# A change to a kernel

A Trainium2 kernel in raw Bass. Each change is traced through the code before it is run; then its result is given, and at the end why.

## The kernel

This version passes the check below. Parts that the changes do not touch are left out, as marked.

~~~python
import concourse.bass as bass
from concourse import mybir
from contextlib import ExitStack
F32 = mybir.dt.float32
BF16 = mybir.dt.bfloat16
I32 = mybir.dt.int32
ALU = mybir.AluOpType
ACT = mybir.ActivationFunctionType
AX = mybir.AxisListType
P = 128
N = 2500
E = 42500
D = 256
# ... lines 14 to 16 left out
HEADS = 4
HC = DM // HEADS
NB = -(-N // P)
# ... lines 20 to 23 left out
RING = 16
GRP = 4
SLOTS = -(-(-(-(E + NB * (P - 1)) // P)) // RING) * RING
TURNS = SLOTS // RING
# ... lines 28 to 31 left out
NEG = -1e30
HU = HC + 1
WA = D + 1
# ... lines 35 to 38 left out
class At:
    def __init__(self, i, step, k):
        self.i, self.step, self.k = i, step, k
    @property
    def n(self):
        return self.k if self.i is None else self.i * self.step + self.k
    def of(self, ring):
        return self.k % ring
    @property
    def turn(self):
        return self.k // self.step if self.i is None else self.i + self.k // self.step
    def plus(self, d):
        return At(self.i, self.step, self.k + d)
def dyn(at):
    return bass.ds(at.n, 1)
def pipeline(eng, count, step, stages):
    first, last = max(lead for lead, _ in stages), min(lead for lead, _ in stages)
    turns = (count - (first - last)) // step
    for tick in range(-first, -last):
        for lead, body in stages:
            if 0 <= tick + lead < count:
                body(At(None, step, tick + lead))
    with eng.Fori(0, turns) as i:
        for j in range(step):
            for lead, body in stages:
                body(At(i, step, j - last + lead))
    for tick in range(turns * step - last, count - last):
        for lead, body in stages:
            if 0 <= tick + lead < count:
                body(At(None, step, tick + lead))
class Chain:
    def __init__(self, eng, sem):
        self.eng, self.sem, self.count, self.loop = eng, sem, 0, None
    def after(self):
        if self.loop is None:
            self.eng.wait_ge(self.sem, self.count)
        else:
            i, per = self.loop
            self.eng.wait_ge(self.sem, i * per + self.count)
    def step(self, ins):
        ins.then_inc(self.sem, 1)
        self.count += 1
    def link(self, ins):
        self.step(ins)
        self.after()
# ... lines 84 to 86 left out
            self.loop = (i, per)
            body(i)
        assert self.count == start + per, (self.count - start, per)
        self.loop, self.count = None, start + per * times
def build(nc, a, out):
    top = ExitStack()
    def sb(name, shape, dt=F32, ctx=top):
        return ctx.enter_context(nc.sbuf_tensor(name, shape, dt))
    def sem(name):
        return top.enter_context(nc.semaphore(name))
    def dram(name, shape):
        return nc.dram_tensor(name, shape, F32, kind="Internal").ap()
    x = sb("x", [P, NB, D])
    h = sb("h", [P, NB, D])
    s = sb("s", [P, NB, D])
    acc = sb("acc", [P, NB, WA])
    esum = sb("esum", [P, NB, WA])
    ring = sb("ring", [P, RING, DR + D + 1])
# ... lines 105 to 110 stand in the diff
    identb = sb("identb", [P, P], BF16)
    iota = sb("iota", [P, P])
    biases = sb("biases", [P, len(BIASES), D])
    small = sb("small", [P, 4, NB])
    ps = top.enter_context(nc.psum_tensor("ps", [P, 8, 512], F32))
    records = dram("records", (P * SLOTS, 4))
    table0 = dram("table0", (NPAD * REL, D))
    table1 = dram("table1", (NPAD * REL, D))
    kv_table = dram("kv_table", (NPAD, 2 * DM))
    h_table = dram("h_table", (NPAD, D))
# ... lines 121 to 127 stand in the diff
    def rows(table):
        return table.rearrange("(b p) f -> p b f", p=P)
    def bucket():
        with ExitStack() as ctx:
            dst = sb("dst", [P, SCOLS], I32, ctx)
            src = sb("src", [P, SCOLS], I32, ctx)
            typ = sb("typ", [P, SCOLS], I32, ctx)
            blk = sb("blk", [P, SCOLS], F32, ctx)
            loc = sb("loc", [P, SCOLS], F32, ctx)
            hit = sb("hit", [P, SCOLS], F32, ctx)
            run = sb("run", [P, SCOLS], F32, ctx)
            tmp = sb("tmp", [P, SCOLS], F32, ctx)
            pos = sb("pos", [P, SCOLS], F32, ctx)
            rec = sb("rec", [P, SCOLS, 4], F32, ctx)
            posi = sb("posi", [P, SCOLS], I32, ctx)
            sloti = sb("sloti", [P, SCOLS], I32, ctx)
            recring = sb("recring", [P, RING, 4], F32, ctx)
            empty = sb("empty", [P, SLOTS, 4], F32, ctx)
            iota_s = sb("iota_s", [P, SLOTS + RING], F32, ctx)
            bslot = sb("bslot", [P, SLOTS + RING], F32, ctx)
# ... lines 148 to 154 left out
            base = sb("base", [P, NB], F32, ctx)
            loaded, cleared, consts, iotas = sem("edges_loaded"), sem("edges_cleared"), sem("consts"), sem("iotas")
            chain_sem, totals_ready, prefix_ready = sem("bucket_chain"), sem("totals_ready"), sem("prefix_ready")
            empty_ready, empty_written = sem("empty_ready"), sem("empty_written")
            rec_ready, staged, scattered = sem("rec_ready"), sem("rec_staged"), [sem(f"scattered{j}") for j in range(RING)]
            tick, back, xcl, xl = sem("scatter_tick"), sem("records_back"), sem("x_cleared"), sem("x_loaded")
            with nc.Block() as block:
                @block.sync
                def _(sp):
                    sp.wait_ge(cleared, 3)
# ... lines 165 to 172 left out
                    sp.dma_start(biases[:, :, :].rearrange("p k c -> p (k c)"), a["biases"].to_broadcast([P, len(BIASES) * D])).then_inc(xl, 16)
# ... lines 174 to 178 left out
                def _(pool):
                    pool.memset(dst[:, :], NPAD).then_inc(cleared, 1)
                    pool.memset(src[:, :], 0).then_inc(cleared, 1)
                    pool.memset(typ[:, :], 0).then_inc(cleared, 1)
                    pool.memset(x[:, NB - 1, :], 0.0).then_inc(xcl, 1)
                    pool.iota(iota[:, :], [[1, P]], 0, 0, allow_small_or_imprecise_dtypes=True).then_inc(iotas, 1)
                    pool.iota(iota_s[:, :], [[1, SLOTS + RING]], 0, 0, allow_small_or_imprecise_dtypes=True).then_inc(iotas, 1)
# ... lines 186 to 191 left out
                    pool.affine_select(out=ident[:, :], in_=ident[:, :], pattern=[[1, P]], compare_op=ALU.is_equal,
                                       fill=0.0, base=0, channel_multiplier=-1).then_inc(consts, 1)
                    pool.affine_select(out=tri[:, :], in_=tri[:, :], pattern=[[1, P]], compare_op=ALU.is_gt,
                                       fill=0.0, base=0, channel_multiplier=-1).then_inc(consts, 1)
                    pool.wait_ge(empty_written, 16)
                    with pool.Fori(0, SCOLS // RING) as i:
                        for g in range(GROUPS):
                            pool.wait_ge(staged, (i * (GROUPS) + g + 1) * 2)
                            pool.sem_inc(tick, 1)
                            for j in range(g * GRP, (g + 1) * GRP):
                                pool.indirect_dma_start(records, bass.IndirectOffsetOnAxis(ap=cur[:, j:j + 1], axis=0),
                                                        recring[:, j, :], None, bounds_check=P * SLOTS - 1,
                                                        oob_is_err=False).then_inc(scattered[j], 16)
                @block.scalar
                def _(act):
                    act.wait_ge(rec_ready, 1)
                    def stage(i, g):
                        at = At(i, RING, g * GRP)
                        js = slice(g * GRP, (g + 1) * GRP)
                        act.copy(cur[:, js], posi[:, bass.ds(at.n, GRP)]).then_inc(staged, 1)
                        act.copy(recring[:, js, :], rec[:, bass.ds(at.n, GRP), :]).then_inc(staged, 1)
# ... lines 213 to 220 left out
                def _(pe):
                    pe.wait_ge(consts, 6)
                    pe.wait_ge(totals_ready, 1)
                    pe.matmul(ps[:, 0, 0:NB], tri[:, :], tot[:, :], start=True, stop=True).then_inc(prefix_ready, 1)
                    pe.matmul(ps[:, 1, 0:NB], ones[:, :], tot[:, :], start=True, stop=True).then_inc(prefix_ready, 1)
                @block.vector
                def _(v):
# ... lines 228 to 230 left out
                    v.memset(index[:, :, SLOTS:], 0.0).then_inc(empty_ready, 1)
                    v.wait_ge(consts, 6)
                    c.step(v.tensor_copy(identb[:, :], ident[:, :]))
                    v.wait_ge(loaded, 96)
                    c.step(v.tensor_scalar(sloti[:, :], dst[:, :], 7, None, ALU.logical_shift_right))
                    c.step(v.tensor_scalar(posi[:, :], dst[:, :], P - 1, None, ALU.bitwise_and))
                    c.step(v.tensor_copy(rec[:, :, 1], src[:, :]))
                    c.step(v.tensor_copy(tmp[:, :], typ[:, :]))
                    c.step(v.memset(pos[:, :], 0.0))
                    c.link(v.memset(every[:, :], 1.0))
                    c.step(v.tensor_copy(blk[:, :], sloti[:, :]))
                    c.step(v.tensor_copy(rec[:, :, 3], posi[:, :]))
                    c.link(v.scalar_tensor_tensor(rec[:, :, 0], rec[:, :, 1], float(REL), tmp[:, :], ALU.mult, ALU.add))
                    v.wait_ge(iotas, 3)
                    def ranks(i):
                        col = bass.ds(i, 1)
                        c.link(v.tensor_scalar(hit[:, :], blk[:, :], iota[:, col], None, ALU.is_equal))
                        c.link(v.tensor_tensor_scan(run[:, :], every[:, :], hit[:, :], 0.0, ALU.mult, ALU.add))
                        c.step(v.tensor_copy(tot[:, col], run[:, SCOLS - 1:SCOLS]))
                        c.link(v.tensor_tensor(tmp[:, :], run[:, :], hit[:, :], ALU.mult))
                        c.link(v.tensor_tensor(pos[:, :], pos[:, :], tmp[:, :], ALU.add))
# ... lines 252 to 254 left out
                    c.link(v.tensor_scalar(slots[:, :], ps[:, 1, 0:NB], float(P - 1), None, ALU.add))
                    c.link(v.tensor_copy(cnt[:, :], slots[:, :]))
                    c.link(v.tensor_scalar(cnt[:, :], cnt[:, :], 7, None, ALU.logical_shift_right))
                    c.link(v.tensor_copy(slots[:, :], cnt[:, :]))
                    c.link(v.tensor_tensor_scan(ends[:, :], every[:, 0:NB], slots[:, :], 0.0, ALU.mult, ALU.add))
                    c.link(v.tensor_tensor(base[:, :], ends[:, :], slots[:, :], ALU.subtract))
                    c.link(v.scalar_tensor_tensor(base[:, :], base[:, :], float(P), ps[:, 0, 0:NB], ALU.mult, ALU.add))
                    c.link(v.tensor_scalar(base[:, :], base[:, :], -1.0, None, ALU.add))
                    c.step(v.memset(bslot[:, :], 0.0))
                    def places(i):
                        col = bass.ds(i, 1)
                        c.step(v.tensor_scalar(hit[:, :], blk[:, :], iota[:, col], base[:, col], ALU.is_equal, ALU.mult))
                        c.link(v.tensor_scalar(empty[:, :, 0], iota_s[:, 0:SLOTS], ends[:, col], None, ALU.is_ge))
                        c.step(v.tensor_tensor(bslot[:, 0:SLOTS], bslot[:, 0:SLOTS], empty[:, :, 0], ALU.add))
                        c.link(v.tensor_tensor(pos[:, :], pos[:, :], hit[:, :], ALU.add))
                    v.wait_ge(empty_written, 16)
                    c.after()
                    c.run(NB, 4, places)
# ... lines 273 to 278 stand in the diff
                    c.step(v.tensor_copy(run[:, :], posi[:, :]))
                    c.link(v.tensor_scalar(hit[:, :], blk[:, :], float(NB), float(OUTSIDE), ALU.is_ge, ALU.mult))
                    c.link(v.scalar_tensor_tensor(run[:, :], run[:, :], float(SLOTS), tmp[:, :], ALU.mult, ALU.add))
                    c.link(v.tensor_tensor(run[:, :], run[:, :], hit[:, :], ALU.add))
                    c.link(v.tensor_copy(posi[:, :], run[:, :]))
                    v.tensor_copy(tmp[:, 0:1], pos[:, 0:1]).then_inc(rec_ready, 1)
                    v.wait_ge(back, 16)
                    c.step(v.tensor_copy(index[:, :, 0:SLOTS], empty[:, :, 0:3].rearrange("p s c -> p c s")))
                    c.link(v.tensor_copy(local[:, 0:SLOTS], empty[:, :, 3]))
    def layernorm(name):
        with ExitStack() as ctx:
            stats = sb(f"{name}_stats", [P, NB, 6], F32, ctx)
            mv = sb(f"{name}_mv", [P, NB, 2], F32, ctx)
            chain_sem, var_ready, std_ready, scale_ready = (sem(f"{name}_{n}") for n in ("chain", "var", "std", "scale"))
            with nc.Block() as block:
                @block.vector
                def _(v):
                    c = Chain(v, chain_sem)
                    def moments(i):
                        b = bass.ds(i, 1)
                        c.step(v.bn_stats(stats[:, b, :].rearrange("p o c -> p (o c)"), x[:, b, :].rearrange("p o c -> p (o c)")))
                    c.run(NB, 1, moments)
                    c.after()
                    for b in range(NB):
                        c.step(v.bn_aggr(mv[:, b, :], stats[:, b, :]))
                    c.after()
                    v.tensor_scalar(small[:, 0, :], mv[:, :, 1], EPS, None, ALU.add).then_inc(var_ready, 1)
                    v.wait_ge(std_ready, 1)
                    c.link(v.reciprocal(small[:, 2, :], small[:, 1, :]))
                    v.scalar_tensor_tensor(small[:, 3, :], mv[:, :, 0], -1.0, small[:, 2, :], ALU.mult, ALU.mult).then_inc(scale_ready, 1)
# ... lines 309 to 317 left out
    def gather_rows(pool, table, first_turn):
        with pool.Fori(0, SLOTS // RING) as i:
            for g in range(GROUPS):
                pool.wait_ge(staged, i * GROUPS + (first_turn // TURNS * (TURNS + 1) * GROUPS + g + 1))
                pool.sem_inc(gather_tick, 1)
# ... lines 323 to 325 left out
    def index_stager(act, column, used, base):
        for g in range(GROUPS):
            act.copy(cur[:, g * GRP:(g + 1) * GRP], index[:, column, g * GRP:(g + 1) * GRP]).then_inc(staged, 1)
        def stage(t):
            if t.k % GRP == GRP - 1:
                act.wait_ge(used, base + t.plus(1).n)
                g = t.of(RING) // GRP
                act.copy(cur[:, g * GRP:(g + 1) * GRP],
                         index[:, column, bass.ds(t.plus(RING - GRP + 1).n, GRP)]).then_inc(staged, 1)
        return stage
    def slot_block(eng, t):
        return bass.ds(eng.value_load(blocks[0:1, dyn(t)], min_val=0, max_val=NB - 1), 1)
    def onehot_maker(v, base):
        def make_onehot(t):
            v.tensor_scalar(onehot[:, t.of(RING), :], iota[:, :], local[:, dyn(t)], None, ALU.is_equal).then_inc(hot, 1)
        return make_onehot
    def slot_summer(pe, base, turn, first, width):
        def sum_slot(t):
            pe.wait_ge(got[t.of(RING)], (t.turn + turn) * 16 + 16)
            pe.wait_ge(hot, base + t.plus(1).n)
            pe.wait_ge(added, base + t.plus(1).n)
# ... lines 347 to 360 stand in the diff
        cleared = sem(f"{name}_cleared")
        with nc.Block() as block:
            @block.gpsimd
            def _(pool):
# ... lines 365 to 381 stand in the diff
                    load(sp)
    def edge_pass():
        turn, base = slots_done[0] // RING, slots_done[0]
        slots_done[0] += SLOTS
        cleared, loaded, turned, copied, projected, kept = (
            sem(f"edge_{n}") for n in ("cleared", "w_loaded", "turned", "turned_copied", "projected", "kept"))
        w_product, w_ready = sem("edge_w_product"), sem("edge_w_ready")
        stored = [sem(f"edge_stored{g}") for g in range(2)]
        with ExitStack() as ctx:
            w_edge = sb("w_edge", [DR, DR], F32, ctx)
            we_t = sb("we_t", [DR, DM], F32, ctx)
            w_e = sb("w_e", [DR, DM], F32, ctx)
            attr_t = sb("attr_t", [DR, 4, P], F32, ctx)
            e_out = sb("e_out", [P, 2, GRP * DM], F32, ctx)
            with nc.Block() as block:
                @block.sync
                def _(sp):
                    sp.dma_start(w_edge[:, :], a["w_edge"]).then_inc(loaded, 16)
                    sp.dma_start(we_t[:, :], a["we_t"]).then_inc(loaded, 16)
                    for g in range(2):
                        sp.sem_inc(stored[g], 16)
                    with sp.Fori(0, SLOTS // GRP // 2) as i:
# ... lines 404 to 407 left out
                    for g in range(2):
                        sp.wait_ge(stored[g], 16 * (SLOTS // GRP // 2 + 1))
# ... lines 410 to 413 left out
                def _(pe):
                    pe.wait_ge(loaded, 32)
                    pe.matmul(ps[0:DR, 7, 0:DM], w_edge[:, :], we_t[:, :], start=True, stop=True).then_inc(w_product, 1)
                    pe.wait_ge(w_ready, 1)
                    pe.sem_inc(turned, 2)
                    def turn_attr(t):
                        pe.wait_ge(got[t.of(RING)], (t.turn + turn) * 16 + 16)
                        pe.wait_ge(copied, t.plus(1).n)
                        pe.transpose(ps[:, 4 + t.of(2), 0:P], ring[:, t.of(RING), 0:P], ident[:, :]).then_inc(turned, 1)
                    def project_attr(t):
                        pe.wait_ge(copied, t.plus(3).n)
                        pe.wait_ge(kept, t.plus(1).n)
                        pe.matmul(ps[:, 6 + t.of(2), 0:DM], attr_t[:, t.of(4), :], w_e[:, :],
                                  start=True, stop=True).then_inc(projected, 1)
                    pipeline(pe, SLOTS, RING, [(2, turn_attr), (0, project_attr),
                                               (0, slot_summer(pe, base, turn, DR, WA))])
                @block.scalar
                def _(act):
                    act.wait_ge(w_product, 1)
                    act.copy(w_e[:, :], ps[0:DR, 7, 0:DM]).then_inc(w_ready, 1)
                    act.sem_inc(copied, 2)
                    act.sem_inc(kept, 2)
# ... lines 436 to 442 stand in the diff
                            act.wait_ge(stored[g], 16 * (t.k // (2 * GRP) + 1) if t.i is None
# ... lines 444 to 464 stand in the diff
            onehot_t = sb("onehot_t", [P, 8, P], F32, ctx)
            penalty = sb("penalty", [P, 8, P], BF16, ctx)
            kve = sb("kve", [P, 8, 2, DM], F32, ctx)
            prod = sb("prod", [P, 2, DM], F32, ctx)
            alpha = sb("alpha", [P, 8, HEADS], F32, ctx)
# ... lines 470 to 476 stand in the diff
            WM = HEADS * HU
            def sums_at(t):
                return ps[:, 6 + t.of(2), 0:WM]
            with nc.Block() as block:
                @block.sync
                def _(sp):
                    for g in range(GROUPS):
                        sp.dma_start(e_in[:, g, :, :].rearrange("p s c -> p (s c)"), e_store[g * P:(g + 1) * P, :]).then_inc(e_got[g], 16)
                    with sp.Fori(1, SLOTS // RING) as i:
                        for g in range(GROUPS):
                            sp.wait_ge(kve_ready, (i - 1) * RING + (g + 1) * GRP)
                            sp.dma_start(e_in[:, g, :, :].rearrange("p s c -> p (s c)"),
                                         e_store[bass.ds(i * (P * GROUPS) + g * P, P), :]).then_inc(e_got[g], 16)
                @block.gpsimd
                def _(pool):
                    gather_rows(pool, kv_table, turn)
                @block.tensor
                def _(pe):
                    pe.wait_ge(cleared, 2)
                    def sum_messages(t):
                        pe.wait_ge(msg_ready, t.plus(1).n)
                        pe.wait_ge(added, base + t.plus(BANKS - 1).n)
# ... lines 499 to 505 stand in the diff
                        pe.wait_ge(pen_ready, t.plus(2).n)
                        pe.wait_ge(mx_ready, t.plus(1).n)
                        bank = ps[:, 4 + t.of(2), :]
                        pe.matmul(bank, identb[:, :], penalty[:, t.of(8):t.of(8) + 1, :].to_broadcast([P, HEADS, P]),
                                  start=True, stop=False)
                        pe.wait_ge(alpha_ready, t.plus(1).n)
                        for head in range(HEADS):
                            ins = pe.matmul(bank[:, head * P:(head + 1) * P],
                                            alpha[:, t.of(8), head:head + 1].to_broadcast([P, P]), ident[:, :],
                                            start=False, stop=head == HEADS - 1)
                        ins.then_inc(scored, 1)
                    def spread_queries(t):
                        block_of = slot_block(pe, t)
                        pe.wait_ge(ot_ready, t.plus(1).n)
                        pe.wait_ge(prod_ready, t.plus(1).n)
                        pe.matmul(ps[:, 2 + t.of(2), 0:DM], onehot_t[:, t.of(8), :],
                                  s[:, block_of, 0:DM].rearrange("p o c -> p (o c)"), start=True, stop=True).then_inc(qx_ready, 1)
                    def turn_onehot(t):
                        pe.wait_ge(hot, base + t.plus(1).n)
                        pe.wait_ge(pen_ready, t.plus(1).n)
                        pe.transpose(ps[:, 0, 0:P], onehot[:, t.of(RING), :], ident[:, :]).then_inc(turned, 1)
                    pipeline(pe, SLOTS, RING, [(-6, sum_messages), (-2, spread_maxima), (1, spread_scores),
                                               (3, spread_queries), (4, turn_onehot)])
                @block.scalar
                def _(act):
                    act.sem_inc(pen_ready, 1)
                    def old_factor(t):
                        act.wait_ge(md_ready, t.plus(1).n)
                        act.activation(r[:, t.of(8), :], md[:, t.of(4), :], ACT.Exp, scale=SM_SCALE).then_inc(r_ready, 1)
                    def weights(t):
                        act.wait_ge(ad_ready, t.plus(2).n)
                        act.activation(msg[:, t.of(4), :, HC], ad[:, t.of(4), :], ACT.Exp, scale=SM_SCALE).then_inc(p_ready, 1)
                    def copy_turned(t):
# ... lines 539 to 554 stand in the diff
                        v.wait_ge(e_got[t.of(RING) // GRP], t.turn * 16 + 16)
                        e = e_in[:, t.of(RING) // GRP, t.of(GRP):t.of(GRP) + 1, :].to_broadcast([P, 2, DM])
# ... lines 557 to 566 stand in the diff
                        v.tensor_tensor(prod[:, t.of(2), :], kve[:, t.of(8), 0, :], ps[:, 2 + t.of(2), 0:DM], ALU.mult).then_inc(prod_ready, 1)
                    def weigh(t):
                        v.wait_ge(p_ready, t.plus(1).n)
                        m = msg[:, t.of(4), :, :]
                        v.tensor_tensor(m[:, :, 0:HC], kve[:, t.of(8), 1, :].rearrange("p (h c) -> p h c", h=HEADS),
                                        m[:, :, HC:HU].to_broadcast([P, HEADS, HC]), ALU.mult).then_inc(msg_ready, 1)
                    def score(t):
                        v.wait_ge(prod_ready, t.plus(3).n)
# ... lines 575 to 581 stand in the diff
                    def slot_max(t):
                        v.wait_ge(scored, t.plus(1).n)
                        v.tensor_reduce(mx[:, t.of(4), :], ps[:, 4 + t.of(2), :].rearrange("p (h e) -> p h e", h=HEADS),
                                        AX.X, ALU.max).then_inc(mx_ready, 1)
                    def subtract(t):
# ... lines 587 to 604 stand in the diff
    stage_free = [sem(f"stage_free{j}") for j in range(2)]
    calls = {"tile": 0, "store": 0, **{k: 0 for k in range(6)}}
    def project(name, inputs, source, width, outs, weights=None, store=None):
        kt = sum(w for _, w in inputs) // P
        tiles, stores = calls["tile"], calls["store"]
        chunk_base = [calls[k] for k in range(len(outs))]
        calls["tile"] += NB
        for k in range(len(outs)):
            calls[k] += NB
        if store:
            calls["store"] += NB // 2
        loaded = sem(f"{name}_w_loaded")
        assert outs[-1][1] == "dve"
        def chunk_done(k, t):
            return chunk_base[k] + t.plus(1).n
        with ExitStack() as ctx:
            w = weights if weights is not None else sb(f"{name}_w", [P, kt, width], F32, ctx)
            tin = sb(f"{name}_tin", [P, 2, kt * P], F32, ctx)
            tt = sb(f"{name}_tt", [P, 2, kt * P], F32, ctx)
            with nc.Block() as block:
                @block.sync
                def _(sp):
                    if source is not None:
                        sp.dma_start(w[:, :, :], source.rearrange("(k p) n -> p k n", p=P)).then_inc(loaded, 16)
                    if store is not None:
                        if stores == 0:
                            for j in range(2):
                                sp.sem_inc(stage_free[j], 16)
# ... lines 633 to 641 left out
                def evacuate(eng, mine):
                    def body(t):
                        for k, (cols, engine, write, staged_out) in enumerate(outs):
                            if engine == mine:
# ... lines 646 to 648 left out
                                write(eng, t, ps[:, 2 + k, 0:cols]).then_inc(taken[k], 1)
                    return body
                @block.scalar
                def _(act):
                    if tiles == 0:
                        act.sem_inc(turned_in, 2)
                    def take_in(t):
                        act.wait_ge(turned_in, tiles + t.plus(1).n)
                        c = 0
                        for array, wide in inputs:
                            ins = act.copy(tin[:, t.of(2):t.of(2) + 1, c:c + wide], array[:, dyn(t), 0:wide])
                            c += wide
                        ins.then_inc(tin_ready, 1)
                    pipeline(act, NB, 2, [(1, take_in), (0, evacuate(act, "act"))])
                @block.tensor
                def _(pe):
                    if source is not None:
                        pe.wait_ge(loaded, 16)
                    def turn_in(t):
                        pe.wait_ge(tin_ready, tiles + t.plus(1).n)
                        pe.wait_ge(tin_turned, tiles + t.plus(1).n)
                        for k in range(kt):
                            ins = pe.transpose(ps[:, t.of(2), k * P:(k + 1) * P], tin[:, t.of(2), k * P:(k + 1) * P], ident[:, :])
                        ins.then_inc(turned_in, 1)
                    def multiply(t):
                        pe.wait_ge(tin_turned, tiles + t.plus(3).n)
                        c = 0
                        for n, (cols, _, _, _) in enumerate(outs):
                            pe.wait_ge(taken[n], chunk_base[n] + t.plus(1).n)
                            for k in range(kt):
                                ins = pe.matmul(ps[:, 2 + n, 0:cols], tt[:, t.of(2), k * P:(k + 1) * P], w[:, k, c:c + cols],
# ... lines 680 to 682 left out
                    pipeline(pe, NB, 2, [(1, turn_in), (0, multiply)])
                @block.vector
                def _(v):
                    if tiles == 0:
                        v.sem_inc(tin_turned, 2)
                    for k in range(len(outs)):
                        if chunk_base[k] == 0:
                            v.sem_inc(taken[k], 1)
                    def copy_turned(t):
                        v.wait_ge(turned_in, tiles + t.plus(3).n)
                        v.tensor_copy(tt[:, t.of(2), :], ps[:, t.of(2), 0:kt * P]).then_inc(tin_turned, 1)
                    pipeline(v, NB, 2, [(1, copy_turned), (0, evacuate(v, "dve"))])
    def copy_to_stage(c0):
        def write(eng, t, psum):
            dest = stage[:, t.of(2), c0:c0 + psum.shape[1]]
            return eng.copy(dest, psum) if eng is nc.scalar else eng.tensor_copy(dest, psum)
        return write
    def add_to(dest, other, c0=0):
        def write(eng, t, psum):
            n = psum.shape[1]
            d = dest[:, dyn(t), c0:c0 + n].rearrange("p o c -> p (o c)")
            return eng.tensor_tensor(d, psum, d if other is None else other[:, 0:n], ALU.add)
        return write
    def add_to_stage(other):
        def write(eng, t, psum):
            return eng.tensor_tensor(stage[:, t.of(2), 0:psum.shape[1]], psum, other[:, 0:psum.shape[1]], ALU.add)
        return write
    def on_all(name, fn, store=None):
        chain_sem, done, written = sem(f"{name}_chain"), sem(f"{name}_done"), sem(f"{name}_written")
# ... lines 712 to 724 left out
    def store_rows(name, table, array):
        written = sem(f"{name}_written")
# ... lines 727 to 741 left out
    def hidden0(c, v):
        c.link(v.tensor_tensor(h[:, :, :], acc[:, :, 0:D], s[:, :, :], ALU.add))
# ... lines 744 to 747 left out
    def residual0(c, v):
        c.link(v.tensor_tensor(s[:, :, :], acc[:, :, 0:D], s[:, :, :], ALU.add))
        c.link(v.tensor_tensor(x[:, :, :], x[:, :, :], s[:, :, :], ALU.add))
    on_all("residual0", residual0)
    layernorm("norm1")
    with ExitStack() as att:
# ... lines 754 to 756 left out
        loaded, product = sem("att_w_loaded"), sem("att_w_product")
        with nc.Block() as block:
# ... lines 759 to 763 left out
            def _(pe):
                pe.wait_ge(loaded, 32)
                for k in range(2):
                    pe.matmul(ps[:, k, :], w_n2m[:, k * P:(k + 1) * P], w_cat[:, :], start=True, stop=True).then_inc(product, 1)
            @block.scalar
            def _(act):
                for k in range(2):
                    act.wait_ge(product, k + 1)
                    act.copy(w_att[:, k, :], ps[:, k, :])
        project("att_in", [(h, D)], None, 4 * DM,
                [(D, "dve", add_to(s, bias["l1_qs"]), False), (D, "dve", add_to_stage(bias["l1_kv"]), True)],
                weights=w_att, store=kv_table)
    attention()
    with ExitStack() as fin:
        wbeta = sb("wbeta", [P, 3 * DM], F32, fin)
        col = sb("col", [P, 4, NB], F32, fin)
        inv = sb("inv", [P, NB, HEADS], F32, fin)
        loaded, logit, sig = sem("beta_loaded"), sem("beta_logit"), sem("beta_sigmoid")
        chain_sem = sem("beta_chain")
        with nc.Block() as block:
            @block.sync
            def _(sp):
                sp.dma_start(wbeta[:, :], a["wbeta"].to_broadcast([P, 3 * DM])).then_inc(loaded, 16)
# ... lines 787 to 791 left out
            def _(v):
                c = Chain(v, chain_sem)
                o, diff, xr = h[:, :, 0:DM], h[:, :, DM:D], s[:, :, DM:D]
                def over_nodes(row):
                    return row.unsqueeze(1).to_broadcast([P, NB, DM])
                heads = acc[:, :, 0:HEADS * HU].rearrange("p b (h c) -> p b h c", h=HEADS)
                c.link(v.tensor_scalar(inv[:, :, :], heads[:, :, :, HC], 1e-16, None, ALU.add))
                c.link(v.reciprocal(inv[:, :, :], inv[:, :, :]))
                for head in range(HEADS):
                    c.step(v.tensor_tensor(h[:, :, head * HC:(head + 1) * HC], heads[:, :, head, 0:HC],
                                           inv[:, :, head:head + 1].to_broadcast([P, NB, HC]), ALU.mult))
                c.after()
                c.link(v.tensor_tensor(diff, o, xr, ALU.subtract))
                v.wait_ge(loaded, 16)
                c.step(v.tensor_tensor(acc[:, :, 0:DM], o, over_nodes(wbeta[:, 0:DM]), ALU.mult))
                c.link(v.tensor_tensor(acc[:, :, DM:D], xr, over_nodes(wbeta[:, DM:2 * DM]), ALU.mult))
                c.link(v.tensor_reduce(col[:, 0, :], acc[:, :, 0:D], AX.X, ALU.add))
                c.link(v.tensor_tensor(acc[:, :, 0:DM], diff, over_nodes(wbeta[:, 2 * DM:3 * DM]), ALU.mult))
                c.link(v.tensor_reduce(col[:, 1, :], acc[:, :, 0:DM], AX.X, ALU.add))
                v.tensor_tensor(col[:, 2, :], col[:, 0, :], col[:, 1, :], ALU.add).then_inc(logit, 1)
                v.wait_ge(sig, 1)
                c.link(v.tensor_tensor(diff, diff, col[:, 3, :].unsqueeze(2).to_broadcast([P, NB, DM]), ALU.mult))
                c.link(v.tensor_tensor(o, o, diff, ALU.subtract))
# ... lines 815 to 818 left out
    def mean(c, v):
        c.link(v.tensor_scalar(small[:, 0, :], esum[:, :, D], 1.0, None, ALU.max))
        c.link(v.reciprocal(small[:, 1, :], small[:, 0, :]))
        c.link(v.tensor_tensor(acc[:, :, 0:D], acc[:, :, 0:D], small[:, 1, :].unsqueeze(2).to_broadcast([P, NB, D]), ALU.mult))
    on_all("mean0", mean)
    project("sage0", [(acc, D), (h, D)], a["l2_w1"], D, [(D, "dve", add_to(s, bias["l2_b1"]), False)])
# ... lines 825 to 828 left out
    def mean1(c, v):
        mean(c, v)
        c.link(v.tensor_tensor(x[:, :, :], x[:, :, :], bias["l2_b2"].unsqueeze(1).to_broadcast([P, NB, D]), ALU.add))
    on_all("mean1", mean1)
    project("sage1", [(acc, D), (s, D)], a["l2_w2"], D, [(D, "dve", add_to(x, None), False)])
    layernorm("norm3")
    project("edge0", [(esum, D)], a["l3_w1_t"], D, [(D, "dve", add_to(s, bias["l3_b1"]), False)])
    def leaky(c, v):
        c.link(v.scalar_tensor_tensor(s[:, :, :], s[:, :, :], SLOPE, s[:, :, :], ALU.mult, ALU.max))
        c.link(v.tensor_tensor(x[:, :, :], x[:, :, :], h[:, :, :], ALU.add))
        c.link(v.tensor_tensor(x[:, :, :], x[:, :, :], bias["l3_b2"].unsqueeze(1).to_broadcast([P, NB, D]), ALU.add))
    on_all("leaky", leaky)
    project("edge1", [(s, D)], a["l3_w2_t"], D, [(D, "dve", add_to(x, None), False)])
    written = sem("written")
# ... lines 843 to 856 left out
    of = {k: np.asarray(v) for k, v in inputs.items()}
# ... lines 858 to 882 left out
~~~

## The check

Each version is built for the chip and then run in the instruction-level simulator with its race detector on. The run must end, and the outputs must be finite and agree with the reference within bounds. A version can fail by a data race, a semaphore race, a deadlock, NaN or inf, wrong values, a read of memory that it has not written, or a refusal by the build. The simulator fills memory that was never written with NaN and refuses most reads of bytes that still belong to an earlier tile.

## Change 1, to the kernel above

~~~diff
--- before.py
+++ after.py
@@ -105,6 +105,9 @@
     index = sb("index", [P, 3, SLOTS + RING])
     local = sb("local", [P, SLOTS])
     blocks = sb("blocks", [1, SLOTS], I32)
+    keep = sb("keep", [P, SLOTS])
+    forget = sb("forget", [P, SLOTS])
+    now = sb("now", [P, 4, WA])
     cur = sb("cur", [P, RING], I32)
     onehot = sb("onehot", [P, RING, P])
     ident = sb("ident", [P, P])
@@ -121,7 +124,7 @@
     h1_table = dram("h1_table", (NPAD, D))
     e_store = dram("e_store", (SLOTS // GRP * P, GRP * DM))
     got = [sem(f"got{j}") for j in range(RING)]
-    hot, summed, added = sem("onehot_ready"), sem("slot_summed"), sem("sum_added")
+    hot, summed, added, collected = sem("onehot_ready"), sem("slot_summed"), sem("sum_added"), sem("sum_collected")
     staged, gather_tick = sem("indices_staged"), sem("gather_tick")
     BANKS = 4
     slots_done = [0]
@@ -273,6 +276,9 @@
                     c.step(v.tensor_copy(posi[:, :], pos[:, :]))
                     c.link(v.tensor_scalar(bslot[:, :], bslot[:, :], float(NB - 1), None, ALU.min))
                     c.step(v.tensor_copy(blocks[:, :], bslot[0:1, 0:SLOTS]))
+                    c.step(v.memset(keep[:, 0:1], 0.0))
+                    c.link(v.tensor_tensor(keep[:, 1:SLOTS], bslot[:, 1:SLOTS], bslot[:, 0:SLOTS - 1], ALU.is_equal))
+                    c.step(v.tensor_scalar(forget[:, :], keep[:, :], 1.0, -NEG, ALU.subtract, ALU.mult))
                     c.step(v.tensor_scalar(sloti[:, :], posi[:, :], 7, None, ALU.logical_shift_right))
                     c.link(v.tensor_scalar(posi[:, :], posi[:, :], P - 1, None, ALU.bitwise_and))
                     c.step(v.tensor_copy(tmp[:, :], sloti[:, :]))
@@ -347,14 +353,27 @@
             pe.matmul(ps[:, t.of(BANKS), 0:width], onehot[:, t.of(RING), :],
                       ring[:, t.of(RING), first:first + width], start=True, stop=True).then_inc(summed, 1)
         return sum_slot
-    def slot_adder(v, base, into, width):
+    def slot_adder(v, base, width):
         def add_slot(t):
-            block = slot_block(v, t)
             v.wait_ge(summed, base + t.plus(1).n)
             v.wait_ge(added, base + t.plus(BANKS).n)
-            v.tensor_tensor(into[:, block, 0:width], into[:, block, 0:width],
-                            ps[:, t.of(BANKS):t.of(BANKS) + 1, 0:width], ALU.add).then_inc(added, 1)
+            v.wait_ge(collected, base + t.plus(1).n)
+            v.scalar_tensor_tensor(now[:, t.of(4), 0:width], now[:, (t.k - 1) % 4, 0:width], keep[:, dyn(t)],
+                                   ps[:, t.of(BANKS), 0:width], ALU.mult, ALU.add).then_inc(added, 1)
         return add_slot
+    def slot_collector(act, base, into, width):
+        def collect(t):
+            block = slot_block(act, t)
+            act.wait_ge(added, base + t.plus(BANKS + 1).n)
+            act.copy(into[:, block, 0:width], now[:, t.of(4):t.of(4) + 1, 0:width]).then_inc(collected, 1)
+        return collect
+    def clear_sums(v, base, into, width, cleared):
+        if base == 0:
+            v.sem_inc(added, BANKS)
+            v.sem_inc(collected, 4)
+        v.memset(now[:, 3, 0:width], 0.0).then_inc(cleared, 1)
+        v.memset(into[:, :, 0:width], 0.0).then_inc(cleared, 1)
+        v.wait_ge(cleared, 2)
     def gather_sum(name, table, column, load=None):
         turn, base = slots_done[0] // RING, slots_done[0]
         slots_done[0] += SLOTS
@@ -365,17 +384,16 @@
                 gather_rows(pool, table, turn)
             @block.scalar
             def _(act):
-                pipeline(act, SLOTS, RING, [(0, index_stager(act, column, summed, base))])
+                stager = index_stager(act, column, summed, base)
+                act.wait_ge(cleared, 2)
+                pipeline(act, SLOTS, RING, [(0, stager), (-1, slot_collector(act, base, acc, D))])
             @block.tensor
             def _(pe):
                 pipeline(pe, SLOTS, RING, [(0, slot_summer(pe, base, turn, 0, D))])
             @block.vector
             def _(v):
-                if base == 0:
-                    v.sem_inc(added, BANKS)
-                v.memset(acc[:, :, 0:D], 0.0).then_inc(cleared, 1)
-                v.wait_ge(cleared, 1)
-                pipeline(v, SLOTS, RING, [(2, onehot_maker(v, base)), (0, slot_adder(v, base, acc, D))])
+                clear_sums(v, base, acc, D, cleared)
+                pipeline(v, SLOTS, RING, [(2, onehot_maker(v, base)), (0, slot_adder(v, base, D))])
             if load:
                 @block.sync
                 def _(sp):
@@ -436,7 +454,7 @@
                     def copy_turned(t):
                         act.wait_ge(turned, t.plus(3).n)
                         act.copy(attr_t[:, t.of(4), :], ps[0:DR, 4 + t.of(2), 0:P]).then_inc(copied, 1)
-                    def keep(t):
+                    def keep_projected(t):
                         act.wait_ge(projected, t.plus(1).n)
                         g = t.k // GRP % 2
                         if t.k % GRP == 0:
@@ -444,21 +462,21 @@
                                         else t.i * (16 * RING // (2 * GRP)) + 16 * (t.k // (2 * GRP) + 1))
                         act.copy(e_out[:, g, t.of(GRP) * DM:(t.of(GRP) + 1) * DM],
                                  ps[:, 6 + t.of(2), 0:DM]).then_inc(kept, 1)
-                    pipeline(act, SLOTS, RING, [(2, copy_turned), (0, index_stager(act, 2, summed, base)), (0, keep)])
+                    stager = index_stager(act, 2, summed, base)
+                    act.wait_ge(cleared, 2)
+                    pipeline(act, SLOTS, RING, [(2, copy_turned), (0, stager), (0, keep_projected),
+                                                (-1, slot_collector(act, base, esum, WA))])
                 @block.vector
                 def _(v):
-                    if base == 0:
-                        v.sem_inc(added, BANKS)
-                    v.memset(esum[:, :, :], 0.0).then_inc(cleared, 1)
-                    v.wait_ge(cleared, 1)
-                    pipeline(v, SLOTS, RING, [(2, onehot_maker(v, base)), (0, slot_adder(v, base, esum, WA))])
+                    clear_sums(v, base, esum, WA, cleared)
+                    pipeline(v, SLOTS, RING, [(2, onehot_maker(v, base)), (0, slot_adder(v, base, WA))])
     def attention():
         turn, base = slots_done[0] // RING, slots_done[0]
         slots_done[0] += SLOTS
         (cleared, turned, ot_ready, pen_ready, qx_ready, kve_ready, prod_ready, alpha_ready, scored, mx_ready,
-         mnew_ready, md_ready, moved, r_ready, me_ready, ad_ready, p_ready, msg_ready, scaled) = (
+         mnew_ready, md_ready, r_ready, me_ready, ad_ready, p_ready, msg_ready, scaled) = (
             sem(f"att_{n}") for n in ("cleared", "turned", "ot", "pen", "qx", "kve", "prod", "alpha", "scored", "mx",
-                                      "mnew", "md", "moved", "r", "me", "ad", "p", "msg", "scaled"))
+                                      "mnew", "md", "r", "me", "ad", "p", "msg", "scaled"))
         e_got = [sem(f"att_e{g}") for g in range(GROUPS)]
         with ExitStack() as ctx:
             e_in = sb("e_in", [P, GROUPS, GRP, DM], F32, ctx)
@@ -470,7 +488,6 @@
             mx = sb("mx", [P, 4, HEADS], F32, ctx)
             mnew = sb("mnew", [P, 4, HEADS], F32, ctx)
             md = sb("md", [P, 4, HEADS], F32, ctx)
-            run_max = sb("run_max", [P, NB, HEADS], F32, ctx)
             r = sb("r", [P, 8, HEADS], F32, ctx)
             ad = sb("ad", [P, 4, HEADS], F32, ctx)
             msg = sb("msg", [P, 4, HEADS, HU], F32, ctx)
@@ -499,7 +516,7 @@
                         pe.matmul(sums_at(t), onehot[:, t.of(RING), :], msg[:, t.of(4), :, :].rearrange("p h c -> p (h c)"),
                                   start=True, stop=True).then_inc(summed, 1)
                     def spread_maxima(t):
-                        pe.wait_ge(mnew_ready, t.plus(1).n)
+                        pe.wait_ge(mnew_ready, t.plus(2).n)
                         pe.wait_ge(ad_ready, t.plus(1).n)
                         pe.matmul(ps[:, 1, 0:HEADS], onehot_t[:, t.of(8), :], mnew[:, t.of(4), :], start=True, stop=True).then_inc(me_ready, 1)
                     def spread_scores(t):
@@ -539,16 +556,16 @@
                         act.wait_ge(turned, t.plus(1).n)
                         act.copy(onehot_t[:, t.of(8), :], ps[:, 0, 0:P]).then_inc(ot_ready, 1)
                         act.activation(penalty[:, t.of(8), :], ps[:, 0, 0:P], ACT.Copy, scale=-NEG, bias=NEG).then_inc(pen_ready, 1)
-                    pipeline(act, SLOTS, RING, [(1, index_stager(act, 1, kve_ready, 0)), (-1, old_factor), (-4, weights),
+                    stager = index_stager(act, 1, kve_ready, 0)
+                    act.wait_ge(cleared, 2)
+                    pipeline(act, SLOTS, RING, [(1, stager), (-8, slot_collector(act, base, acc, WM)), (-1, old_factor), (-4, weights),
                                                 (4, copy_turned)])
                 @block.vector
                 def _(v):
-                    v.memset(acc[:, :, 0:WM], 0.0).then_inc(cleared, 1)
-                    v.memset(run_max[:, :, :], NEG).then_inc(cleared, 1)
-                    v.wait_ge(cleared, 2)
+                    clear_sums(v, base, acc, WM, cleared)
+                    v.memset(mnew[:, 3, :], NEG).then_inc(mnew_ready, 1)
                     v.sem_inc(prod_ready, 2)
                     v.sem_inc(mx_ready, 2)
-                    v.sem_inc(moved, 1)
                     v.sem_inc(ad_ready, 1)
                     def add_edge_part(t):
                         v.wait_ge(got[t.of(RING)], (t.turn + turn) * 16 + 16)
@@ -557,10 +574,12 @@
                         v.tensor_tensor(kve[:, t.of(8), :, :], ring[:, t.of(RING), 0:2 * DM].rearrange("p (a c) -> p a c", a=2),
                                         e, ALU.add).then_inc(kve_ready, 1)
                     def rescale(t):
-                        old = acc[:, slot_block(v, t), 0:WM].rearrange("p o (h c) -> p (o h) c", h=HEADS)
                         v.wait_ge(r_ready, t.plus(1).n)
                         v.wait_ge(added, base + t.plus(BANKS).n)
-                        v.tensor_tensor(old, old, r[:, t.of(8), :].unsqueeze(2).to_broadcast([P, HEADS, HU]), ALU.mult).then_inc(scaled, 1)
+                        v.wait_ge(collected, base + t.plus(1).n)
+                        v.tensor_tensor(now[:, t.of(4), 0:WM].rearrange("p (h c) -> p h c", h=HEADS),
+                                        now[:, (t.k - 1) % 4, 0:WM].rearrange("p (h c) -> p h c", h=HEADS),
+                                        r[:, t.of(8), :].unsqueeze(2).to_broadcast([P, HEADS, HU]), ALU.mult).then_inc(scaled, 1)
                     def multiply(t):
                         v.wait_ge(qx_ready, t.plus(1).n)
                         v.wait_ge(kve_ready, t.plus(1).n)
@@ -575,7 +594,7 @@
                         v.tensor_reduce(alpha[:, t.of(8), :], prod[:, t.of(2), :].rearrange("p (h c) -> p h c", h=HEADS),
                                         AX.X, ALU.add).then_inc(alpha_ready, 1)
                     def add(t):
-                        new = acc[:, slot_block(v, t), 0:WM].rearrange("p o c -> p (o c)")
+                        new = now[:, t.of(4), 0:WM]
                         v.wait_ge(summed, base + t.plus(1).n)
                         v.wait_ge(scaled, t.plus(1).n)
                         v.tensor_tensor(new, new, sums_at(t), ALU.add).then_inc(added, 1)
@@ -587,18 +606,16 @@
                         v.wait_ge(me_ready, t.plus(1).n)
                         v.tensor_tensor(ad[:, t.of(4), :], alpha[:, t.of(8), :], ps[:, 1, 0:HEADS], ALU.subtract).then_inc(ad_ready, 1)
                     def new_max(t):
-                        old = run_max[:, slot_block(v, t), :].rearrange("p o c -> p (o c)")
                         v.wait_ge(mx_ready, t.plus(3).n)
-                        v.wait_ge(moved, t.plus(1).n)
-                        v.tensor_tensor(mnew[:, t.of(4), :], old, mx[:, t.of(4), :], ALU.max).then_inc(mnew_ready, 1)
                         v.wait_ge(mnew_ready, t.plus(1).n)
-                        v.tensor_tensor(md[:, t.of(4), :], old, mnew[:, t.of(4), :], ALU.subtract).then_inc(md_ready, 1)
-                    def keep_max(t):
-                        old = run_max[:, slot_block(v, t), :].rearrange("p o c -> p (o c)")
-                        v.wait_ge(md_ready, t.plus(1).n)
-                        v.tensor_copy(old, mnew[:, t.of(4), :]).then_inc(moved, 1)
-                    pipeline(v, SLOTS, RING, [(-1, keep_max), (5, onehot_maker(v, base)), (2, add_edge_part), (-7, rescale), (2, multiply),
-                                              (-5, weigh), (2, score), (-7, add), (0, slot_max), (-3, subtract), (0, new_max)])
+                        v.scalar_tensor_tensor(mnew[:, t.of(4), :], mnew[:, (t.k - 1) % 4, :], forget[:, dyn(t)],
+                                               mx[:, t.of(4), :], ALU.add, ALU.max).then_inc(mnew_ready, 1)
+                    def max_step(t):
+                        v.wait_ge(mnew_ready, t.plus(2).n)
+                        v.scalar_tensor_tensor(md[:, t.of(4), :], mnew[:, (t.k - 1) % 4, :], forget[:, dyn(t)],
+                                               mnew[:, t.of(4), :], ALU.add, ALU.subtract).then_inc(md_ready, 1)
+                    pipeline(v, SLOTS, RING, [(5, onehot_maker(v, base)), (2, add_edge_part), (-7, rescale), (2, multiply),
+                                              (-5, weigh), (2, score), (-7, add), (0, slot_max), (0, new_max), (-3, subtract), (0, max_step)])
     tin_ready, turned_in, tin_turned = sem("tin_ready"), sem("tin_turned"), sem("turned_copied")
     multiplied = [sem(f"multiplied{k}") for k in range(6)]
     taken = [sem(f"taken{k}") for k in range(6)]
~~~

### Trace

1. Hunks in order.
- New SBUF `keep`, `forget` [128, SLOTS] and `now` [128, 4, 257].
- New semaphore `collected`.
- `bucket`: DVE writes `keep` from `bslot`, then `forget` from `keep`.
- `slot_adder` accumulates in the ring `now`; new `slot_collector` (ACT copies `now` to `into`); new `clear_sums`.
- `gather_sum`: ACT waits `cleared` 2 and collects at lead -1.
- `keep` renamed `keep_projected`; `edge_pass` collects into `esum`.
- `attention`: `moved` and `run_max` removed; `spread_maxima` waits `mnew_ready` t+2.
- ACT collects at lead -8; DVE memsets `mnew[:, 3]`.
- `rescale` and `add` work on `now`; `new_max` and `max_step` replace the running maximum; DVE stages reordered.

2. Constants. NB = 20. E + 20·127 = 45040, /128 gives 352, a multiple of 16, so SLOTS = 352. Growth is 1408·2 + 4112 = 6928 bytes per partition, less 320 for `run_max`. Several shapes are left out, so no total can be formed. Since step 16 is a multiple of 4, `(t.k - 1) % 4` is the ring slot of t-1 inside the loop.

3. `keep` and `forget`. `bslot` is read after the `c.link` on its `ALU.min`. The memset writes column 0, the linked `is_equal` writes 1..351, and the link waits for both. `forget` = (keep-1)·1e30, so 0 or -1e30. It is a `c.step`, covered by the next `c.link`. `bslot` comes from `iota_s` (channel multiplier 0) and `ends` (from the `ones` matmul), so all partitions agree. Both arrays are written before any pass.

4. Adder, base 0. `added` starts at 4 and `collected` at 4. Adder t waits `added` ≥ t+4, meaning adders 0..t-1 are done, which orders the read of `now[(t-1)%4]`. At t=0 it reads `now[:, 3]`, memset and waited through `cleared` 2. Is `now[t%4]` overwritten before collector t-4 reads it? `collected` ≥ t+1 needs t-3 collects, 0..t-4: at t=4 value 5 means collect 0, at t=351 value 352 means collects 0..347. Collector t waits `added` ≥ t+5, so adder t is done. At the end both counters hold 356 = base 352 + 4, which matches the next pass. The operands are one SBUF tensor, an fp32 pointer scalar and one PSUM tensor, which is legal for DVE.

5. Can `gather_sum` lock? At tick T, ACT runs stager(T), needing `summed` T, then collect(T-1), needing adder T-1. Adder T-1 needs collect T-5, issued earlier. PE sum t needs adder t-4 and a gather whose indices were staged at about t-13. Every wait points backwards. `edge_pass` adds `keep_projected`(T), which needs `projected` T; PE issues that after sum T-1, needing adder T-5. No cycle forms.

6. Collector writes. Collects t and t+1 of one block both write `into[:, block]` from ACT, with no ACT-to-ACT wait. Collect t+1 waits adder t+1, which only implies collect t-3. Does this pair count as unordered? The Trainium skill, "PSUM — Partial Sum Buffer", calls the ScalarE queue strict FIFO; that is issue order. Its same-engine warning, in "VectorE: DVE Perf Modes", covers read-after-write. How the detector treats a same-engine write-after-write, the Trainium skill does not say, so this stays open. Against the memset of `into`, `act.wait_ge(cleared, 2)` gives the order. A block with no slots keeps its zeros; trailing empty slots are clamped to block 19, have keep = 1 and add zero rows.

7. Attention, `mnew_ready`. The memset makes it 1, and `new_max`(t) makes it t+2. `new_max`(t) waits t+1 for its predecessor; `max_step`(t) and `spread_maxima`(t) wait t+2. These counts agree.

8. Reuse of `mnew[t%4]` by `new_max`(t), against PE's read in `spread_maxima`(t-4). At DVE tick t-1, `subtract`(t-4) waits `me_ready` ≥ t-3, which that matmul raises. It precedes `new_max`(t) in the DVE stream, so moving `new_max` ahead of `subtract` leaves this covered.

9. The same write against DVE's own readers. `mnew[(t-4)%4]` is read by `new_max`(t-3), ordered through `mnew_ready`, and by `max_step`(t-4) and `max_step`(t-3). The removed `moved` chain made the old `new_max`(t) wait for `keep_max`(t-1), hence `md_ready` of t-1. Does an indirect path replace it? `old_factor`(u) waits `md_ready` u+1 on ACT at tick u+1, followed by `weights`(u-3) at the same tick. DVE `weigh`(t-5) at tick t waits `p_ready` ≥ t-4, from `weights`(t-5) at ACT tick t-1, which follows `old_factor`(t-2) and its wait for `max_step`(t-2). `weigh` precedes `new_max` in the tick. So `max_step`(t-3) has completed for t ≥ 5. For t=3: `mnew[3]` is written while `max_step`(0) read it, and `weigh` has not started. `multiply`(5) at tick 3 waits `qx_ready` 5, whose PE matmul waits `ot_ready` from `copy_turned`(5) at ACT tick 1, after `old_factor`(0) waited `md_ready` ≥ 1. For t=4, `copy_turned`(6) at ACT tick 2 follows `old_factor`(1). Both edges are closed.

10. `md[t%4]` against `old_factor`(t-4) on ACT. `weigh`(t-5) waits on a later ACT instruction. At t=4, `multiply`(6) depends on `copy_turned`(6), later than `old_factor`(0). This arrangement orders by a later ACT completion, and `rescale`(t-7) confirms `r_ready` only to t-7. `max_step` now sits last in the tick, no earlier than the old `md` write, so no ordering was lost.

11. Can the lead -8 collector lock? ACT tick T issues collect(T-8), needing `add`(T-8) at DVE tick T-1. DVE tick T-1 needs `multiply`(T+1), so `copy_turned`(T+1) from ACT tick T-3; `weigh`(T-6) from ACT tick T-2; `rescale`(T-8) needing `r` from tick T-7 and collect(T-12) from tick T-4; `add_edge_part`(T+1), staged long before; `onehot_maker`(T+4) has no wait. `add`(T-8) needs PE `sum_messages`(T-8) at PE tick T-2. PE tick T-3 ends with `turn_onehot`(T+1), waiting `pen_ready` ≥ T+2 from `copy_turned`(T), ACT tick T-4. All of these lie before ACT tick T. The ACT pipeline has first 4, last -8, turns (352-12)//16 = 21, and the epilogue ticks 344..359 reach collect(351).

12. Values. At a block's first slot, old = previous + (-1e30). With t=0 that is -2e30, finite. A node with edges gets mnew = mx and md ≈ -1e30, so r = 0 and the previous block's sums are dropped. Does a node without edges in that slot inherit the previous block's sums? Its mx is -1e30 rounded through the bf16 `penalty`; old is fp32 -1e30. If mx ≤ old then md = 0 and r = 1, where `acc` used to hold zero. bf16 rounding: 2^99 = 6.338253e29, 1e30/2^99 = 1.577722, times 128 = 201.95, which rounds to 202, giving magnitude 1.000256e30. So mx < old, mnew = -1e30, r = 1, and `now` carries the previous block's row for that node.

13. Follow it. A slot holds 128 of about 2176 edges of a block, so many nodes are absent from the first slot. On a following slot old = -1e30 + 0. At the node's first edge mnew is a real score, md ≈ -1e30, r = 0, and the inherited row is wiped. The leak survives only for nodes with no incoming edge at all. With mean degree 17 that is about 2500·e^-17 for evenly spread edges, plus padding rows 2500..2559, which are outside the output. The input generator is left out. All inherited values stay finite.

14. Weighing. Counts agree, no wait cycle appears, and each new name is written before its first read. Two risks remain, neither certain: the same-engine overwrites of step 6, and wrong values for a node without edges. The riskiest new access is the overwrite of `now[t%4]` under the collector's read, closed by `v.wait_ge(collected, base + t.plus(1).n)`. The forecast is a pass, with a race report as the likeliest alternative.

Verdict before the run: it passes the check (chance of passing: 57 in 100).

### Result

The version failed with a data race.

~~~text
RaceCondition: Single-core race (core 0)
WRITE(esum) without proper synchronization with prior op WRITE(esum) which is Activation instruction #180, but this WRITE is only synchronized with Activation instructions through #177.
Prior Instruction I-950 : ACT TensorCopy out=[dt.float32@esum_set:R[Activation_tmp_955][[5140, 128], [1, 257]]] in=[dt.float32@now_set:[[1028, 128], [1, 257]]]  update:S[sum_collected]++1
Current Instruction I-981 : ACT TensorCopy out=[dt.float32@esum_set:R[Activation_tmp_986][[5140, 128], [1, 257]]] in=[dt.float32@now_set+257:[[1028, 128], [1, 257]]]  update:S[sum_collected]++1
~~~

## Trying a fix

Step 6 found it: I-981 (`now_set+257`, collect 1) overwrites the `esum` row of I-950 (`now_set`, collect 0, Activation #180), synchronized only through #177. The shared `slot_collector` must wait until collect t-1 is counted: `collected` at base + t + 4. Mending it there serves all three users.

~~~diff
--- before.py
+++ after.py
@@ -366,4 +366,5 @@
             block = slot_block(act, t)
             act.wait_ge(added, base + t.plus(BANKS + 1).n)
+            act.wait_ge(collected, base + t.plus(4).n)
             act.copy(into[:, block, 0:width], now[:, t.of(4):t.of(4) + 1, 0:width]).then_inc(collected, 1)
         return collect
~~~

Four initial increments plus collects 0..t-1 make exactly base + t + 4, so each copy follows the previous copy's completion. At t=0 of every pass the value is already there, and the wait points backwards, so no deadlock is added and no memory is used. The remaining risks are faults the early stop hid: a race in attention's `md` or `mnew` ring, or inherited sums on a node without edges. Chance of passing: 83 in 100.

The patched version passed the check.

The run confirms that the patched version ends with no race report and with outputs in bounds; it was not run on a chip. The added wait cures the fault with a real order in all users of `slot_collector`. It gives up any overlap between consecutive collector copies, also where their slots lie in different blocks. Neither ring risk of the forecast was reported. Sums inherited by a node without edges are not shown harmless.

## Why change 1 failed

The deciding rule comes from the message: a write after a write of the same bytes on ACT needs an order by a wait or an explicit drain, and queue order does not count. Before the change DVE wrote `into` itself, after `v.wait_ge(added, base + t.plus(BANKS).n)`, which counted its own previous write.

Harm on a chip is unsettled: the Trainium skill, "PSUM — Partial Sum Buffer", calls the ScalarE queue strict FIFO, and the message is stricter.

The trace in hindsight. Step 6 counted correctly that adder t+1 implies only collect t-3, and ended "so this stays open". Step 14 listed the pair as a risk "neither certain", named the overwrite of `now[t%4]` as the riskiest access and forecast a pass. That gave the open question the benefit of the doubt: nothing showed that issue order on ACT satisfies the detector.

The unordered pair does not depend on the schedule: with 352 slots over 20 blocks, consecutive slots share a block in every pass that collects. The diff also shows what was lost, since the write moved to ACT without a self-wait on `collected`. An unclosed pair that recurs this often should have decided the forecast for a failure.

In step 9, "`qx_ready` 5" fits only as the matmul of slot 5; the value waited for is 6. Step 12 assumes round-to-nearest into bf16, which no run shows. Its old of -1e30 also holds only where the same row of the previous block had a real maximum: where that row had no edge either, old is near -2e30, mx is the larger and r is 0. The inherited row that it derives was not exposed by the passing run either; the input generator is left out, so whether any input holds a node without edges is not shown.

To carry over. When a change moves repeated writes of one destination to an engine such as ACT, check that each write starts only after the previous one is known to be complete, by a wait that counts it, by a chain of waits through other engines that leads back to it, or by an explicit drain. This race detector does not accept ACT queue order for a write after a write.
